# A change to a kernel

A Trainium2 kernel in raw Bass for eight cores. Each change is traced through the code before it is run; then its result is given, and at the end why.

## The inputs

From the reference program:

~~~python
kernel_name = 'mk_metaformer_d2_conv_nchw128_8f74b1'
~~~

The reference program's inputs, by name, type and shape, before any split over the cores:

~~~text
x: float32 [16, 128, 28, 28]
L0_conv_W: float32 [128, 128, 3, 3]
L0_ffn_sigma: float32 [16]
L0_ffn_phi: float32 [4096, 16]
L0_ffn_M_u: float32 [4, 3, 128, 128]
L0_ffn_M_phi_plus: float32 [4, 16, 128, 128]
L0_ffn_M_phi_minus: float32 [4, 16, 128, 128]
L0_ffn_log_weights: float32 [4]
L0_ffn_gumbel: float32 [4]
L1_conv_weights: float32 [128, 128, 3, 3]
L1_conv_bias: float32 [128]
L1_ffn_gate_w: float32 [64, 128]
L1_ffn_gate_b: float32 [64]
L1_ffn_weight1: float32 [64, 129, 512]
L1_ffn_weight2: float32 [64, 513, 128]
~~~

## The kernel

This version passes the check below. Parts that the changes do not touch are left out, as marked.

~~~python
from contextlib import ExitStack
import concourse.bass as bass
from concourse import mybir
F32 = mybir.dt.float32
BF16 = mybir.dt.bfloat16
ALU = mybir.AluOpType
ACT = mybir.ActivationFunctionType
AX_X = mybir.AxisListType.X
CORES = 8
IMAGES = 16
B, C, H, W = IMAGES // CORES, 128, 28, 28
T = H * W
HALF = T // 2
ROWS = H // 2
# ... lines 15 to 18 left out
RG = 32
HOLD_START, HOLD_NORM, HOLD_MAX, HOLD_TURN = 9, 4, 17, 5
STRIPS = 4
STRIP = HALF // STRIPS
GROUPS = 4
PER_GROUP = C // GROUPS
SLOT_SETS = 4
N_OPT, K_F, N_LAG = 4, 16, 3
FRACS = (1, 2, 4, 8)
NF = T // 2
PT, PN = 98, T // 2 // 98
SLOTS = 128 // K_F
MAT_PART = (0, 1, 2, 0, 1, 2, 0, 1)
HAT_PART = (0, 0, 0, 1, 1, 1, 2, 2)
# ... lines 33 to 37 left out
QUAD = 4
CHUNK_QUADS = (13, 12, 12, 12, 13, 12, 12, 12)
# ... lines 40 to 44 left out
YR = 2 * B * 2 * QUAD
E, HID, O = 64, 512, 128
HC = HID // 128
TT, NT = 112, T // 112
EG = E // GROUPS
TE = 4
TSTEPS = EG // TE
# ... lines 52 to 65 left out
class Tile:
    def __init__(self, j, tap, merged):
# ... lines 68 to 70 left out
        self.cols = slice(int(self.dx == 0), W - int(self.dx == 2))
# ... lines 72 to 82 left out
PIECE_STEPS = STEPS // PIECES
# ... lines 84 to 107 left out
def act_runs():
    on = {(t.j, t.tap, g) for tiles in DISTANCE_STEPS[:PIECE_STEPS] for g, t in enumerate(tiles) if t.on_act}
    runs = []
    for j, tap, g in sorted(on):
        if (j, tap, g - 1) not in on:
# ... lines 113 to 115 left out
            runs.append((j, tap, slice(g, stop)))
    return runs
class Mem:
    def __init__(self, nc, ctx, tag):
        self.nc, self.ctx, self.tag = nc, ctx, tag
    def sb(self, name, shape, dt=F32, side="left"):
        return self.ctx.enter_context(self.nc.sbuf_tensor(f"{self.tag}_{name}", shape, dt, side=side))
# ... lines 123 to 128 left out
    def sems(self, names):
        return [self.sem(s) for s in names.split()]
def cols(h):
    return slice(h * HALF, (h + 1) * HALF)
def strip(i):
    return slice(i * STRIP, (i + 1) * STRIP)
def grid(ap):
    return ap.rearrange("p (h w) -> p h w", w=W)
def frame_inner(xpad):
    def inner(q):
        b, h = divmod(q, 2)
        return xpad[:, b, 1 + ROWS * h:1 + ROWS * (h + 1), 1:W + 1]
    return inner
def quarter(x, first=0):
    def at(q):
        b, h = divmod(q, 2)
        return x[:, b, first + h * HALF:first + (h + 1) * HALF]
    return at
def hold_clock(pe, const, bank, n):
    for _ in range(n):
        pe.matmul(bank[:, 0:C], const["mean"][:], const["mean"][:], start=True, stop=True)
class Norm:
    def __init__(self, nc, ctx, tag, const, eps, stat, source, inner, room=None):
        m = Mem(nc, ctx, tag)
        self.const, self.eps, self.stat, self.source, self.inner = const, eps, stat, source, inner
# ... lines 154 to 158 left out
        self.mean_ok, self.centred, self.squared, self.var_ok, self.sd_ok, self.rs_ok, self.spread, self.normed = m.sems(
            "mean_ok centred squared var_ok sd_ok rs_ok spread normed")
    def pe_means(self, pe, image_in=None):
        for q in range(QUARTERS):
            if image_in and q % 2 == 0:
                pe.wait_ge(*image_in[q // 2])
            pe.matmul(self.stat[q][:, 0:HALF], self.const["mean"][:], self.source(q), start=True, stop=True).then_inc(self.mean_ok, 1)
    def pe_variances(self, pe):
        for q in range(QUARTERS):
            pe.wait_ge(self.squared, q + 1)
            for i in range(STRIPS):
                mm = pe.matmul(self.stat[0][RG * q:RG * (q + 1), 0:STRIP], self.const["gather"][:, RG - 1 - i:2 * RG - 1 - i],
                               self.sq[:, q, strip(i)], start=(i == 0), stop=(i == STRIPS - 1))
        mm.then_inc(self.var_ok, 1)
        hold_clock(pe, self.const, self.stat[QUARTERS - 1], HOLD_NORM)
    def pe_spreads(self, pe):
        pe.wait_ge(self.rs_ok, 1)
        for i in range(STRIPS):
            for q in range(QUARTERS):
                rows = slice(RG * q, RG * (q + 1))
                mm = pe.matmul(self.stat[q][:, strip(i)], self.const["spread"][rows, i], self.sd[rows], start=True, stop=True)
                if i == STRIPS - 1:
                    mm.then_inc(self.spread, 1)
# ... lines 182 to 185 left out
    def act_roots(self, act):
        act.wait_ge(self.var_ok, 1)
        act.activation(self.sd, self.stat[0][:, 0:STRIP], ACT.Sqrt, bias=self.const["eps"][:, self.eps:self.eps + 1])\
           .then_inc(self.sd_ok, 1)
    def dve_centre(self, dve):
        for q in range(QUARTERS):
            dve.wait_ge(self.mean_ok, q + 1)
            dve.tensor_tensor(self.inner(q), grid(self.source(q)), grid(self.stat[q][:, 0:HALF]), ALU.subtract).then_inc(self.centred, 1)
    def dve_scale(self, dve):
        for q in range(QUARTERS):
            dve.wait_ge(self.spread, q + 1)
            dve.tensor_tensor(self.inner(q), self.inner(q), grid(self.stat[q][:, 0:HALF]), ALU.mult).then_inc(self.normed, 1)
# ... lines 198 to 200 left out
def layer0_distance(nc, dram, const, gates, x, fp, parts_stored):
    wts, hard, sig = gates["wts"], gates["hard"], gates["sig"]
    with ExitStack() as ctx:
        m = Mem(nc, ctx, "a")
        z = m.sb("z", [128, B, 1 + T + 1])
# ... lines 206 to 209 left out
        signed_sum = m.sb("signed_sum", [128, C])
        edge_sum = m.sb("edge_sum", [RG, C])
        edges = m.sb("edges", [RG, T])
        sides = m.sb("sides", [RG, 4])
        selectors = m.sb("selectors", [128, PER_GROUP * PER_GROUP])
        signed_all = m.sb("signed_all", [128, 1])
        ones = m.sb("ones", [128, C])
        row3 = m.sb("row3", [128, B, T])
        box = m.sb("box", [128, B, T])
        diff = m.sb("diff", [128, SLOT_SETS, GROUPS, B, T])
# ... lines 220 to 225 left out
        phi = m.sb("phi", [PT, 2, PN, RG])
        dft = m.sb("dft", [PT, 2, T])
        norm = Norm(nc, ctx, "an", const, 0, fp, quarter(x), lambda q: grid(quarter(z, 1)(q)))
        strips = dft[:], norm.sq[0:PT].rearrange("p (a h) t -> p a (h t)", a=2)
        acc = m.banks("acc", QUARTERS)
        w_in, ident_in, small_in, cand_in, const_ok, cleared, spread_ok = m.sems(
            "w_in ident_in small_in cand_in const_ok cleared spread_ok")
        x_in = m.sems("x_in0 x_in1")
        step, gate_neg, exp_ok, sig_ok, framed, ones_ok, neg_ok, tables_ok = m.sems(
            "step gate_neg exp_ok sig_ok framed ones_ok neg_ok tables_ok")
        sum_copied, summed, phi_in, signs_ok, constants_ok, constants_taken, act_tile, dve_tile, set_free = m.sems(
            "sum_copied summed phi_in signs_ok constants_ok constants_taken act_tile dve_tile set_free")
        SIGNED, SIGN_SUMS = 1, 2 + GROUPS
        combined, cut = m.sems("combined cut")
        strip_in = m.sems("strip_in0 strip_in1")
        strip_used, edges_ok = m.sems("strip_used edges_ok")
        EDGES_DONE = 9
        block = ctx.enter_context(nc.Block())
        FILTERS = {FILTER_STEP + FILTER_EVERY * i: i for i in range(PN)}
        def image(t):
            return z[:, :, 1:1 + T].rearrange("p b (h w) -> p b h w", w=W)[
# ... lines 247 to 252 left out
        def _(sp):
# ... lines 254 to 257 left out
            sp.dma_start(const["ident"][:], dram["ident"]).then_inc(ident_in, 16)
            sp.dma_start(w[:], dram["w0"]).then_inc(w_in, 16)
            def load_strip(i):
# ... lines 261 to 264 left out
                sp.dma_start(strips[i % 2], dram["dft"][:, :, i]).then_inc(strip_in[i % 2], 16)
            sp.dma_start(phi[:], dram["phi"]).then_inc(phi_in, 16)
            for piece in range(PIECES):
                part = slice(piece * PIECE, (piece + 1) * PIECE)
# ... lines 269 to 271 left out
                if piece == 0:
                    for i in range(PN):
# ... lines 274 to 279 left out
        def _(pool):
            pool.memset(z[:, :, 0:1], 0.0).then_inc(framed, 1)
            pool.memset(z[:, :, T + 1:T + 2], 0.0).then_inc(framed, 1)
# ... lines 283 to 292 left out
        def _(act):
# ... lines 294 to 302 left out
            for n, tiles in enumerate(DISTANCE_STEPS):
                piece, at = divmod(n, PIECE_STEPS)
                if at in CUT_AT:
                    part = CUT_AT[at]
# ... lines 307 to 309 left out
                    act.activation(mpart[:, part], ab[:], ACT.Copy).then_inc(cut, 1)
                if n == SUMS_STEP - 1:
                    act.activation(row3[:], z[:, :, 1:1 + T], ACT.Copy).then_inc(sum_copied, 1)
                if n == SUMS_STEP + 2:
                    act.wait_ge(summed, 2)
                    act.activation(box[:], row3[:], ACT.Copy).then_inc(sum_copied, 1)
# ... lines 316 to 325 left out
        def _(dve):
# ... lines 327 to 331 left out
            dve.memset(const["mean"][:], 1.0 / C).then_inc(const_ok, 1)
            dve.memset(const["eps"][:, 0:1], EPS_C)
            dve.memset(const["eps"][:, 1:2], EPS_T)
            dve.memset(const["gather"][:], 0.0).then_inc(cleared, 1)
            dve.wait_ge(cleared, 1)
            dve.memset(const["gather"][:, RG - 1:RG], 1.0 / C).then_inc(const_ok, 1)
            dve.wait_ge(small_in, 48)
            then(dve.tensor_tensor(soft[:], logw[:], gum[:], ALU.add))
            then(dve.tensor_reduce(col[:, 0:1], soft[:], AX_X, ALU.max))
            dve.tensor_scalar(col[:, 1:2], col[:, 0:1], -1.0, None, ALU.mult).then_inc(gate_neg, 1)
            norm.dve_centre(dve)
            dve.wait_ge(ident_in, 16)
            for q in range(QUARTERS):
                rows = slice(RG * q, RG * (q + 1))
                dve.tensor_copy(const["spread"][rows], const["ident"][rows, RG * q:RG * q + STRIPS, None].to_broadcast([RG, STRIPS, C]))\
                   .then_inc(spread_ok, 1)
            dve.wait_ge(w_in, 16)
            dve.tensor_scalar(neg[:], w[:], -1.0, None, ALU.mult).then_inc(neg_ok, 1)
            norm.dve_invert(dve)
            dve.wait_ge(exp_ok, 1)
            then(dve.tensor_reduce(col[:, 2:3], soft[:], AX_X, ALU.add))
            then(dve.reciprocal(col[:, 3:4], col[:, 2:3]))
            then(dve.tensor_scalar(soft[:], soft[:], col[:, 3:4], None, ALU.mult))
            norm.dve_scale(dve)
            def gate_step(i):
# ... lines 357 to 360 left out
                elif i <= N_OPT:
                    then(dve.tensor_tensor(hard[:, i - 1:i], same[:, i - 1:i], col[:, 5:6], ALU.mult))
                    then(dve.tensor_tensor(col[:, 5:6], col[:, 5:6], hard[:, i - 1:i], ALU.subtract))
                else:
                    then(dve.tensor_tensor(wts[:], hard[:], soft[:], ALU.subtract))
                    then(dve.tensor_tensor(wts[:], wts[:], soft[:], ALU.add))
            def sum_step(i):
                if i < 2:
                    dve.wait_ge(sum_copied, 1)
                    dst = row3[:].rearrange("p b (h w) -> p b h w", w=W)
                    src = z[:, :, 1:1 + T].rearrange("p b (h w) -> p b h w", w=W)
                    to, of = (slice(1, W), slice(0, W - 1)) if i == 0 else (slice(0, W - 1), slice(1, W))
                    to, of = dst[:, :, :, to], src[:, :, :, of]
                else:
                    dve.wait_ge(sum_copied, 2)
                    to, of = (slice(W, T), slice(0, T - W)) if i == 2 else (slice(0, T - W), slice(W, T))
                    to, of = box[:, :, to], row3[:, :, of]
                if i % 2:
                    dve.wait_ge(summed, i)
                dve.tensor_tensor(to, to, of, ALU.add).then_inc(summed, 1)
            def edges_step(i):
                table = edges[:].rearrange("r (h w) -> r h w", w=W)
                taps = const["ident"][0:RG, 0:TAPS].rearrange("r (y x) -> r y x", x=3)
                if i == 0:
                    dve.memset(edges[:], 0.0).then_inc(edges_ok, 1)
                    for k, its in enumerate((taps[:, 0, :], taps[:, 2, :], taps[:, :, 0], taps[:, :, 2])):
                        dve.tensor_reduce(sides[:, k:k + 1], its, AX_X, ALU.add).then_inc(edges_ok, 1)
# ... lines 388 to 395 left out
            def signs_step(g):
                if g == 0:
                    dve.wait_ge(tables_ok, 4)
                    dve.tensor_tensor(signed[:], signed[:], w[:], ALU.mult).then_inc(signs_ok, 1)
                    dve.wait_ge(signs_ok, SIGNED)
                    dve.tensor_scalar(over[:], signed[:], 0.0, None, ALU.max).then_inc(signs_ok, 1)
                dve.tensor_reduce(signed_sum[:, g * PER_GROUP:(g + 1) * PER_GROUP], signed[:, :, :, g], AX_X, ALU.add).then_inc(signs_ok, 1)
            def matrix_step(piece, i):
# ... lines 404 to 408 left out
                if i == 0:
                    v = dve.tensor_scalar(total[:], cand[:, 0], wts[:, 0:1], None, ALU.mult)
                elif i < N_OPT:
                    v = dve.scalar_tensor_tensor(total[:].rearrange("p a c -> p (a c)"), cand[:, i].rearrange("p a c -> p (a c)"),
                                                 wts[:, i:i + 1], total[:].rearrange("p a c -> p (a c)"), ALU.mult, ALU.add)
                elif i == N_OPT:
                    if piece:
                        dve.wait_ge(cut, 3 * piece)
                    dve.tensor_tensor(ab[:, 0], total[:, 0], total[:, 1], ALU.add)
                    v = dve.tensor_tensor(ab[:, 1], total[:, 0], total[:, 1], ALU.subtract)
                else:
                    part = i - N_OPT - 1
                    dve.wait_ge(cut, 3 * piece + part + 1)
                    v = dve.tensor_tensor(ab[:], ab[:], mpart[:, part], ALU.subtract)
# ... lines 423 to 425 left out
            for n, tiles in enumerate(DISTANCE_STEPS):
# ... lines 427 to 432 left out
                for _, g in mine:
# ... lines 434 to 437 left out
                    else:
                        dve.tensor_scalar(tile(n, g), z[:, :, t.dx:t.dx + T], scalar, None, ALU.max).then_inc(dve_tile, 1)
                    done += 1
                    made[g] = done
                for alone, g in mine:
                    if not alone:
# ... lines 444 to 446 left out
                        under = tile(n, g)[:, :, W:T]
                        dve.scalar_tensor_tensor(under, z[:, :, dx:dx + T - W], w[:, t.j, t.merged, g:g + 1], under, ALU.max, ALU.add)\
# ... lines 449 to 458 left out
                if n == EDGES_STEP + 2:
                    dve.wait_ge(constants_ok, 1)
                    dve.tensor_copy(signed_all[:], fp[1][:, 0:1]).then_inc(constants_taken, 1)
                    dve.wait_ge(constants_ok, 2)
                    dve.tensor_copy(edge_sum[:].rearrange("p (g j) -> p j g", g=GROUPS),
                                    fp[2][0:RG, 0:C].rearrange("p (j g) -> p j g", g=GROUPS)).then_inc(constants_taken, 1)
                piece, at = divmod(n, PIECE_STEPS)
                if at in MATRIX_AT:
                    matrix_step(piece, MATRIX_AT[at])
            dve.wait_ge(set_free, STEPS)
            for q in range(1, QUARTERS, 2):
                dve.tensor_scalar(quarter(x)(q), acc[q][:, 0:HALF], signed_all[:, 0:1], None, ALU.add)
        @block.tensor
        def _(pe):
            pe.wait_ge(const_ok, 2)
            hold_clock(pe, const, norm.stat[QUARTERS - 1], HOLD_START)
            norm.pe_means(pe, [(x_in[b], 16) for b in range(B)])
            norm.pe_variances(pe)
            pe.wait_ge(spread_ok, QUARTERS)
            norm.pe_spreads(pe)
            pe.wait_ge(tables_ok, 2)
            acts, dves = 0, 0
            for n, tiles in enumerate(DISTANCE_STEPS):
                if n == EDGES_STEP:
                    pe.wait_ge(ones_ok, 1)
                    pe.wait_ge(signs_ok, SIGN_SUMS)
                    pe.matmul(fp[1][:, 0:1], signed_sum[:], ones[:, 0:1], start=True, stop=True, skip_group_check=True).then_inc(constants_ok, 1)
                    outer = [tap for tap in range(TAPS) if tap != TAPS // 2]
                    for tap in outer:
                        mm = pe.matmul(fp[2][0:RG, 0:C], selectors[:, tap * PER_GROUP:(tap + 1) * PER_GROUP], over[:, :, tap, :],
                                       start=(tap == outer[0]), stop=(tap == outer[-1]), skip_group_check=True)
                    mm.then_inc(constants_ok, 1)
                if n >= EDGES_STEP + 8 and n % 8 == EDGES_STEP % 8 and (n - EDGES_STEP) // 8 - 1 < QUARTERS:
                    q = (n - EDGES_STEP) // 8 - 1
                    b, h = divmod(q, 2)
                    pe.wait_ge(summed, 4)
                    pe.matmul(acc[q][:, 0:HALF], const["ident"][:], quarter(x)(q), start=False, stop=False, skip_group_check=True)
                    pe.matmul(acc[q][:, 0:HALF], ones[:], box[:, b, cols(h)], start=False, stop=False, skip_group_check=True)
                    pe.wait_ge(edges_ok, EDGES_DONE)
                    pe.wait_ge(constants_taken, 2)
                    pe.matmul(acc[q][:, 0:HALF], edge_sum[:], edges[:, cols(h)], start=False, stop=False, skip_group_check=True)
                if n in FILTERS:
                    i = FILTERS[n]
                    pe.wait_ge(phi_in, 16)
                    pe.wait_ge(strip_in[i % 2], 16 * (i // 2 + 1))
                    for g in range(GROUPS):
                        odd, h = divmod(g, 2)
                        mm = pe.matmul(fp[0][RG * g:RG * (g + 1), 0:NF], phi[:, odd, i], strips[i % 2][:, odd, h * NF:(h + 1) * NF],
                                       start=(i == 0), stop=(i == PN - 1), skip_group_check=True)
                    mm.then_inc(strip_used, 1)
                acts += sum(t.on_act for t in tiles)
                dves += sum(not t.on_act for t in tiles) + sum(t.merged is not None for t in tiles)
                pe.wait_ge(act_tile, acts)
                pe.wait_ge(dve_tile, dves)
                for q in range(QUARTERS):
                    b, h = divmod(q, 2)
                    for g, t in enumerate(tiles):
                        r0, r1 = t.rows_of_half(h)
                        at = tile(n, g)[:, b, cols(h)].rearrange("p (h w) -> p h w", w=W)[:, r0:r1, t.cols]
                        to = acc[q][RG * g:RG * (g + 1), 0:HALF].rearrange("p (h w) -> p h w", w=W)[:, r0:r1, t.cols]
                        mm = pe.matmul(to, selectors[:, t.j * PER_GROUP:(t.j + 1) * PER_GROUP], at,
                                       start=(n == 0), stop=(n == STEPS - 1), skip_group_check=True)
                mm.then_inc(set_free, 1)
def chunk_table(tab, n):
    first = sum(CHUNK_QUADS[:n])
    return tab[:, first:first + CHUNK_QUADS[n]]
def spectral_forward(nc, dram, const, gates, sp_, mat, mat_in, tab, tab_out, x, fp, parts_stored):
    PAD = N_LAG - 1
# ... lines 527 to 535 stand in the diff
        hat = m.sb("hat", [128, NF])
        hpart = m.sb("hpart", [128, 3, NF], BF16)
        reach = m.sb("reach", [128, N_OPT])
        turned = m.banks("turned", 2 * B)
        arp = turned
        norm = Norm(nc, ctx, "bn", const, 1, turned, quarter(x), lambda q: grid(quarter(us, PAD)(q)))
# ... lines 542 to 575 stand in the diff
            norm.pe_variances(pe)
            norm.pe_spreads(pe)
# ... lines 578 to 612 stand in the diff
            for part in range(1, 3):
                act.wait_ge(hats_left, part)
                act.activation(hpart[:, part], hat[:], ACT.Copy).then_inc(hats_cut, 1)
# ... lines 616 to 635 stand in the diff
            def then(ins):
                count[0] += 1
                ins.then_inc(step, 1)
                dve.wait_ge(step, count[0])
            dve.tensor_scalar(hat[:], fp[0][:, 0:NF], sig[:, 0:1], None, ALU.mult).then_inc(hat_taken, 1)
            norm.dve_centre(dve)
            for part in range(2):
                dve.wait_ge(hats_cut, part + 1)
                dve.tensor_tensor(hat[:], hat[:], hpart[:, part], ALU.subtract).then_inc(hats_left, 1)
            norm.dve_invert(dve)
            then(dve.memset(sp_["mask"][:], 1.0))
            for i in range(N_OPT):
                v = dve.tensor_reduce(reach[:, i:i + 1], hard[:, 0:i + 1], AX_X, ALU.add)
                if i < N_OPT - 1:
                    v.then_inc(step, 1)
                    count[0] += 1
            then(v)
            norm.dve_scale(dve)
            lo = 0
            for i in reversed(range(N_OPT)):
                hi = T // FRACS[i]
                dve.tensor_scalar(sp_["mask"][:, lo:hi], sp_["mask"][:, lo:hi], reach[:, i:i + 1], None, ALU.mult).then_inc(step, 1)
                count[0] += 1
                lo = hi
            dve.wait_ge(mu_in, 16)
            flat = muw[:].rearrange("p s e -> p (s e)")
            then(dve.tensor_scalar(flat, mu[:, 0].rearrange("p s e -> p (s e)"), wts[:, 0:1], None, ALU.mult))
            for i in range(1, N_OPT):
                v = dve.scalar_tensor_tensor(flat, mu[:, i].rearrange("p s e -> p (s e)"), wts[:, i:i + 1], flat, ALU.mult, ALU.add)
                if i < N_OPT - 1:
                    then(v)
# ... lines 667 to 675 stand in the diff
                dve.tensor_tensor(ar[:, q], arp[q][:, 0:HALF], sp_["mask"][:, cols(h)], ALU.mult).then_inc(ar_masked, 1)
                dve.wait_ge(ar_masked, q + 1)
                dve.tensor_tensor(quarter(x)(q), quarter(x)(q), ar[:, q], ALU.add)
def banks_of(n):
    nq = CHUNK_QUADS[n]
    return [(y, min(GROUPS, nq - GROUPS * y)) for y in range(-(-nq // GROUPS))]
def store_rows(eng, dram, yc, n, y, quads, y_out):
    for f in range(QUAD):
        if quads == 1:
            own = yc[RG * f + f:RG * (f + 1):QUAD, y, 0:C]
        else:
            own = yc[f:RG * quads:QUAD, y, f * C:(f + 1) * C]
        eng.dma_start(dram["yt"][n, y, f, 0:YR // QUAD * quads], own).then_inc(y_out, 16)
def load_rows(eng, dram, ys, n, y_in):
    nq = CHUNK_QUADS[n]
    full = nq // GROUPS
    rows = dram["yt"][n].rearrange("y f (g w r) e -> r (y f g) w e", g=GROUPS, r=2)
    for r in range(2):
        first = r * QUAD * nq
        eng.dma_start(ys[first:first + GROUPS * QUAD * full, n], rows[r, 0:GROUPS * QUAD * full]).then_inc(y_in, 16)
        if nq % GROUPS:
            first += GROUPS * QUAD * full
            eng.dma_start(ys[first:first + QUAD, n], rows[r, GROUPS * QUAD * full::GROUPS]).then_inc(y_in, 16)
def spectral_apply(nc, dram, sp_, mat, mat_in, tab, tab_out, gf1, ys, yc_last, idft, rows_in, late_out, idft_in):
    EQ = 4
    NQ = C // EQ
    GB = 4
    SETS = 2 * CHUNKS
    with ExitStack() as ctx:
        m = Mem(nc, ctx, "bm")
        gf = [m.sb("gf0", [128, 2 * FMAX, C])[:], gf1]
        uc = m.sb("uc", [128, 2, FMAX // QUAD, UC])
        yc = m.sb("yc", [128, YB, 512])
        gp = m.psum("gp", GB)
        yp = m.psum("yp", YB)
        g_made, g_act, g_dve, y_made, y_act, y_dve, applied = m.sems("g_made g_act g_dve y_made y_act y_dve applied")
        uc_in = m.sems("uc_in0 uc_in1")
        uc_copied = m.sem("uc_copied")
        y_out = [m.sem(f"y_out{y}") for y in range(YB)]
        block = ctx.enter_context(nc.Block())
        SPLIT = (1, 3)
        def pieces(n):
            out = []
            for y, quads in banks_of(n):
                for ri in range(2):
                    if quads < GROUPS:
                        out.append((y, quads, ri, slice(0, C), NQ))
                        continue
                    parts = 2 if 2 * y + ri in SPLIT else 1
                    for h in range(parts):
                        out.append((y, quads, ri, slice(h * 512 // parts, (h + 1) * 512 // parts), GB * (len(out) + 1)))
            return out
        def by_column(odd, nf):
            return gf[odd].rearrange("p f e -> p (f e)")[:, 0:2 * nf * C].rearrange("p (e f) -> p e f", f=2 * nf)
        def uses(n, y):
            return sum(1 for i in range(n) if GROUPS * y < CHUNK_QUADS[i])
        def copies(n, y):
            return sum(uses(n, b) for b in range(y % 2, YB, 2)) + y // 2 + 1
        def gather_rows(eng, group):
            for n in ROW_GROUPS[group]:
                for y, _ in banks_of(n):
                    eng.wait_ge(y_out[y], 16 * QUAD * (uses(n, y) + 1))
                load_rows(eng, dram, ys, n, rows_in[group])
        @block.sync
        def _(sp):
            def load_table(n):
# ... lines 742 to 755 left out
            for half, chunks in enumerate((slice(0, CHUNKS // 2), slice(CHUNKS // 2, CHUNKS))):
                sp.dma_start(idft[:, chunks], dram["idft"][:, chunks]).then_inc(idft_in[half], 16)
# ... lines 758 to 764 left out
        def _(pe):
            def make(s, q):
                n, odd = divmod(s, 2)
                nf, f0 = QUAD * CHUNK_QUADS[n], chunk_start(n)
                if s < 2 and q == 0:
                    pe.wait_ge(mat_in[odd], 16 * SLOTS)
# ... lines 771 to 773 left out
                for e in range(EQ):
                    mm = pe.matmul(gp[:, q % GB, e * 2 * nf:(e + 1) * 2 * nf], mat[:, odd, q * EQ + e],
                                   sp_["hats"][:, odd].rearrange("p (r f) -> p r f", r=2)[:, :, f0:f0 + nf],
                                   start=True, stop=True)
                mm.then_inc(g_made, 1)
            def apply(s, y, quads, ri, columns):
                n, odd = divmod(s, 2)
                nf = QUAD * CHUNK_QUADS[n]
                table = uc[:, n % 2].rearrange("c q (t s) -> c q t s", t=2)
                matrices = by_column(odd, nf)
                first, last = columns.start == 0, quads == 1 or columns.stop == 512
                if y == 0 and ri == 0 and first:
# ... lines 786 to 789 left out
                    elif odd == 0:
                        pe.wait_ge(uc_in[n % 2], 16 * (n // 2))
                if odd == 0 and ri == 0 and first and uses(n, y):
                    before = max(i for i in range(n) if GROUPS * y < CHUNK_QUADS[i])
                    pe.wait_ge(y_dve if y % 2 else y_act, copies(before, y))
                for g in range(GROUPS):
                    quad = GROUPS * y + (0 if quads == 1 else g)
                    f = ri * nf + QUAD * quad
                    own = slice(f + g, f + g + 1) if quads == 1 else slice(f, f + QUAD)
                    wide = own.stop - own.start
                    mm = pe.matmul(yp[RG * g:RG * (g + 1), y, columns], table[:, quad, ri, YR // 2 * odd:YR // 2 * odd + YR],
                                   matrices[:, columns.start // wide:columns.stop // wide, own],
                                   start=(odd == 0 and ri == 0), stop=(odd == 1 and ri == 1 and last))
                if ri == 1 and last:
                    if (y, quads) == banks_of(n)[-1]:
                        mm.then_inc(applied, 1)
                    elif odd:
                        mm.then_inc(y_made, 1)
# ... lines 808 to 816 left out
        def take(eng, copy, mine, g_taken, y_taken):
            def matrices(s, q):
                n, odd = divmod(s, 2)
                nf = QUAD * CHUNK_QUADS[n]
                if q == mine:
                    if s == 1:
                        eng.wait_ge(tab_out, 16 * (CHUNKS - 2))
                        eng.wait_ge(uc_copied, 2)
                    if s >= 2:
                        eng.wait_ge(applied, s - 1)
                eng.wait_ge(g_made, s * NQ + q + 1)
                out = by_column(odd, nf)[:, q * EQ:(q + 1) * EQ]
                copy(out, gp[:, q % GB, 0:EQ * 2 * nf].rearrange("p (e f) -> p e f", e=EQ)).then_inc(g_taken, 1)
            def results(n, y, quads):
                last = n == CHUNKS - 1
                if last:
                    eng.wait_ge(g_made, (SETS - 1) * NQ)
                elif uses(n, y):
                    eng.wait_ge(y_out[y], 16 * QUAD * uses(n, y))
                banks = banks_of(n)
                if (y, quads) == banks[-1]:
                    eng.wait_ge(applied, 2 * n + 2)
                else:
                    eng.wait_ge(y_made, sum(len(banks_of(i)) - 1 for i in range(n)) + y + 1)
                wide = 1 if quads == 1 else QUAD
                to, of = (t[:, y, 0:wide * C] for t in (yc_last if last else yc, yp))
                copy(to.rearrange("p (f e) -> p f e", f=wide), of.rearrange("p (e f) -> p f e", f=wide)).then_inc(y_taken, 1)
            for q in range(mine, NQ, 2):
                matrices(0, q)
            for s in range(SETS):
                n, odd = divmod(s, 2)
                mine_left = [(y, quads) for y, quads in banks_of(n) if odd and y % 2 == mine]
# ... lines 849 to 856 left out
        def _(act):
            take(act, lambda o, i: act.activation(o, i, ACT.Copy), 0, g_act, y_act)
# ... lines 859 to 861 left out
def load_experts(eng, dram, w1, w1_in, loads, first=0):
    for i in loads:
        to, of = ((i - n) * W1_STEP for n in (first, 0))
        eng.dma_start(w1[:, to:to + W1_STEP], dram["w1"][:, of:of + W1_STEP]).then_inc(w1_in[i], 16)
def inverse_and_conv(nc, dram, const, mask, x, ys, yc_last, idft, part, rows_in, late_out, idft_in, room, gate, gate_in,
                     w1a, w1b, w1_in, w2a, w2_in):
    with ExitStack() as ctx:
        m = Mem(nc, ctx, "cc")
        xpad = m.sb("xpad", [128, B, HP, WP])
        w = m.sb("w", [128, TAPS, C])
        bias = m.sb("bias", [128, 1])
        inv = m.banks("inv", 2 * B)
        norm = Norm(nc, ctx, "cn", const, 0, m.banks("stat", QUARTERS), quarter(x), frame_inner(xpad), room)
        acc = inv
        inv_ok, masked, last_out, restored, conv_ok, w_in, framed = m.sems("inv_ok masked last_out restored conv_ok w_in framed")
# ... lines 877 to 881 left out
        def _(sp):
            sp.wait_ge(late_out, 16 * QUAD * len(banks_of(last - 1)))
# ... lines 884 to 886 left out
            sp.wait_ge(last_out, 16 * QUAD * len(banks_of(last)))
# ... lines 888 to 903 left out
        def _(pe):
            def back(k, p, n):
                used = 2 * QUAD * CHUNK_QUADS[n]
                return pe.matmul(inv[2 * k + p][:, 0:HALF], ys[0:used, n, B * p + k], idft[0:used, n, p],
                                 start=(n == 0), stop=(n == last))
            for group, chunks in enumerate(ROW_GROUPS):
                pe.wait_ge(rows_in[group], 16 * sum(loads(n) for n in chunks))
                for n in chunks:
                    pe.wait_ge(idft_in[n // (CHUNKS // 2)], 16)
                    for k in range(B):
                        for p in range(2):
                            mm = back(k, p, n)
                            if n == last:
                                mm.then_inc(inv_ok, 1)
# ... lines 918 to 922 left out
            for q in range(QUARTERS):
                b, h = divmod(q, 2)
                pe.wait_ge(norm.normed, 2 * b + 2)
                for tap in range(TAPS):
                    dy, dx = divmod(tap, 3)
                    r0 = h * ROWS + dy
                    mm = pe.matmul(acc[q][:, 0:HALF], w[:, tap], xpad[:, b, r0:r0 + ROWS, dx:dx + W],
                                   start=(tap == 0), stop=(tap == TAPS - 1))
                mm.then_inc(conv_ok, 1)
# ... lines 932 to 936 left out
        def _(dve):
            for k in range(B):
                for p in range(2):
                    dve.wait_ge(inv_ok, 2 * k + p + 1)
                    dve.tensor_tensor(part[:, 2 * k + p], inv[2 * k + p][:, 0:HALF], mask[:, p:T:2], ALU.mult).then_inc(masked, 1)
                for p in range(2):
                    dve.wait_ge(masked, 2 * k + p + 1)
                    dve.tensor_tensor(x[:, k, p:T:2], x[:, k, p:T:2], part[:, 2 * k + p], ALU.add).then_inc(restored, 1)
# ... lines 945 to 948 left out
            for q in range(QUARTERS):
                dve.wait_ge(conv_ok, q + 1)
                dve.scalar_tensor_tensor(quarter(x)(q), acc[q][:, 0:HALF], bias[:, 0:1], quarter(x)(q), ALU.add, ALU.add)
def layer1_route(nc, dram, const, x, probs, px, room, gate, gate_in, w2b, w2_in):
    with ExitStack() as ctx:
        m = Mem(nc, ctx, "cr")
        z = m.sb("z", [128, B, T])
        zt = m.sb("zt", [TT, B, NT, C])
# ... lines 957 to 959 left out
        turned = m.psum("turned", 4)
# ... lines 961 to 963 left out
        norm = Norm(nc, ctx, "ctn", const, 1, [turned[:, q] for q in range(QUARTERS)], quarter(x), lambda q: grid(quarter(z)(q)), room)
        lg, rest = (norm.sq.rearrange("p q t -> p (q t)")[:, i * T:(i + 1) * T] for i in range(2))
        pt = z[0:TT].rearrange("p b t -> p (b t)")[:, 0:NT * B * E].rearrange("p (i e) -> p i e", i=NT)
        logits_ok, biased, neg_ok, exp_ok, step, kept = m.sems("logits_ok biased neg_ok exp_ok step kept")
        turn_ok, turn_taken, summed, px_zero = m.sems("turn_ok turn_taken summed px_zero")
# ... lines 969 to 977 left out
        def _(pool):
            pool.wait_ge(kept, 1)
            pool.memset(px[:], 0.0).then_inc(px_zero, 1)
        @block.tensor
        def _(pe):
# ... lines 983 to 987 left out
            for h in range(2):
                for k in range(B):
                    mm = pe.matmul(lgp[h][E * k:E * (k + 1), 0:HALF], gw, z[:, k, cols(h)], start=True, stop=True)
                mm.then_inc(logits_ok, 1)
            def turn(banks, source):
                for i in range(NT):
                    mm = pe.transpose(turned[0:TT, banks + i // 4, (i % 4) * C:(i % 4 + 1) * C], source[:, i * TT:(i + 1) * TT],
                                      const["ident"][:])
                mm.then_inc(turn_ok, 1)
            for k in range(B):
                turn(2 * k, z[:, k])
            hold_clock(pe, const, sum_p, HOLD_MAX)
            pe.wait_ge(kept, 1)
            pe.wait_ge(turn_taken, 1)
            turn(0, pr[:])
            hold_clock(pe, const, sum_p, HOLD_TURN)
            pe.wait_ge(turn_taken, 3)
            for k in range(B):
                for i in range(NT):
                    mm = pe.matmul(sum_p[:, E * k:E * (k + 1)], zt[:, k, i], pt[:, i, E * k:E * (k + 1)],
                                   start=(i == 0), stop=(i == NT - 1))
            mm.then_inc(summed, 1)
        @block.scalar
        def _(act):
# ... lines 1012 to 1018 left out
            def take(dst, banks, n):
                act.wait_ge(turn_ok, n)
                act.activation(dst[:, 0:4].rearrange("p i c -> p (i c)"), turned[0:TT, banks], ACT.Copy)
                act.activation(dst[:, 4:NT].rearrange("p i c -> p (i c)"), turned[0:TT, banks + 1, 0:(NT - 4) * C], ACT.Copy)\
                   .then_inc(turn_taken, 1)
# ... lines 1024 to 1029 left out
        def _(dve):
# ... lines 1031 to 1040 left out
            dve.tensor_scalar(col[:, 1:2], col[:, 0:1], -1.0, None, ALU.mult).then_inc(neg_ok, 1)
            dve.wait_ge(exp_ok, 1)
            then(dve.reciprocal(col[:, 3:4], col[:, 2:3]))
            then(dve.tensor_scalar(pr[:], pr[:], col[:, 3:4], None, ALU.mult))
# ... lines 1045 to 1048 left out
            dve.tensor_tensor(pr[:], pr[:], rest, ALU.subtract).then_inc(kept, 1)
            dve.wait_ge(summed, 1)
            dve.wait_ge(px_zero, 1)
            for k in range(B):
                dve.tensor_copy(px[:].rearrange("p g e c -> p g (e c)")[:, :, k:k + (EG - 1) * (RG + B) + 1:RG + B],
                                sum_p[:, E * k:E * (k + 1)].rearrange("p (g e) -> p g e", g=GROUPS))
def layer1_experts(nc, dram, const, px, w1a, w1b, w1_in, w2a, w2b, w2_in, probs, x):
    SHIFT = TE * (TSTEPS - 1)
# ... lines 1057 to 1059 left out
    with ExitStack() as ctx:
# ... lines 1061 to 1064 left out
        ht = m.sb("ht", [128, 2, HC, 128 + RG])
# ... lines 1066 to 1071 left out
        b1_in, b2_in, biased, gelu_ok, turn_ok, ht_ok, ht_pad, out_ok, eo_ok, picked, et_ok, sum_ok, added, out = m.sems(
            "b1_in b2_in biased gelu_ok turn_ok ht_ok ht_pad out_ok eo_ok picked et_ok sum_ok added out")
        w1_used, pick_zero, pick_ok = m.sems("w1_used pick_zero pick_ok")
# ... lines 1075 to 1085 left out
        def store(eng, first):
            for q in range(first, QUARTERS, 2):
                eng.wait_ge(added, q + 1)
                eng.dma_start(quarter(dram["out"])(q), quarter(x)(q)).then_inc(out, 16)
# ... lines 1090 to 1104 left out
        def _(pool):
            pool.memset(ht[:, :, :, 128:128 + RG], 0.0).then_inc(ht_pad, 1)
            pool.memset(pick[:], 0.0).then_inc(pick_zero, 1)
            pool.wait_ge(pick_zero, 1)
            for e in range(TE):
                pool.tensor_copy(pick[:, e, SHIFT:].rearrange("p (k g i) -> p k g i", k=B, g=GROUPS)[:, :, :, e],
                                 const["ident"][:].rearrange("p (g i k) -> p k g i", g=GROUPS, k=B)[:, :, :, e]).then_inc(pick_ok, 1)
        @block.tensor
        def _(pe):
            def turn(half):
                pe.wait_ge(gelu_ok, half + 1)
                if half:
                    pe.wait_ge(ht_ok, half)
                for c in range(HC):
                    mm = pe.transpose(tp[:, c * 128:(c + 1) * 128], hid[:, c:HID:HC], const["ident"][:])
                mm.then_inc(turn_ok, 1)
            def own_rows(t):
# ... lines 1122 to 1124 left out
                for e in range(TE):
                    first = SHIFT - TE * t
                    mm = pe.matmul(et_p[:, 0:O], pick[:, e, first:first + B * E], eo[:, t, e * O:(e + 1) * O],
                                   start=(t == 0 and e == 0), stop=(t == TSTEPS - 1 and e == TE - 1))
                if t == TSTEPS - 1:
                    mm.then_inc(picked, 1)
            for e in range(EG):
# ... lines 1132 to 1135 left out
                w1, at = (w1a, e) if e < W1_PARTS[0] else (w1b, e - W1_PARTS[0])
                half, i = divmod(e, EG // 2)
                for g in range(GROUPS):
                    mm = pe.matmul(hp[half][RG * g:RG * (g + 1), :], px[:, g, e], w1[:, at, g], start=(i == 0), stop=(i == EG // 2 - 1))
                if e % W1_STEP == W1_STEP - 1:
                    mm.then_inc(w1_used, 1)
            pe.wait_ge(ht_pad, 1)
            for t in range(TSTEPS):
                half = t // (TSTEPS // 2)
                if t == 1:
                    turn(1)
                pe.wait_ge(ht_ok, half + 1)
                for c in range(HC):
                    weights, there, count = w2(W2_LOADS * t + c // HALF_C, c % HALF_C)
                    pe.wait_ge(there, count)
                    for g in range(GROUPS):
                        first = RG * g + B * TE * t
                        mm = pe.matmul(op[t][RG * g:RG * (g + 1), :], ht[:, half, c, first:first + RG], weights[:, g],
                                       start=(c == 0), stop=(c == HC - 1))
                mm.then_inc(out_ok, 1)
# ... lines 1156 to 1164 left out
        def _(act):
            for half in range(2):
                act.wait_ge(biased, half + 1)
                act.activation(hid[:], hid[:], ACT.Gelu).then_inc(gelu_ok, 1)
                act.wait_ge(turn_ok, half + 1)
                act.activation(ht[:, half, :, 0:128], tp[:].rearrange("p (c k) -> p c k", c=HC), ACT.Copy).then_inc(ht_ok, 1)
            store(act, 1)
        @block.vector
        def _(dve):
            dve.wait_ge(b1_in, 16)
            for half in range(2):
                dve.wait_ge(w1_used, (half + 1) * EG // 2 // W1_STEP)
                if half:
                    dve.wait_ge(turn_ok, half)
                dve.tensor_tensor(hid[:], hp[half][:], b1[:], ALU.add).then_inc(biased, 1)
# ... lines 1180 to 1184 left out
            dve.tensor_tensor(et[:], et_p[:, 0:O], b2[:], ALU.add).then_inc(et_ok, 1)
            for q in range(QUARTERS):
                dve.wait_ge(sum_ok, q + 1)
                dve.tensor_tensor(quarter(x)(q), acc[q][:, 0:HALF], quarter(x)(q), ALU.add).then_inc(added, 1)
def build(nc, dram):
    with ExitStack() as ctx:
        m = Mem(nc, ctx, "k")
        spread = m.sb("spread", [128, QUARTERS * STRIPS, C])[:]
        const = {"ident": m.sb("ident", [128, 128]), "mean": m.sb("mean", [128, 128]), "eps": m.sb("eps", [128, 2]),
                 "gather": m.sb("gather", [128, 2 * RG - 1]), "spread": spread[:, 0:STRIPS]}
        x = m.sb("x", [128, B, T])
        parts_stored, late_out = m.sems("parts_stored late_out")
        rows_in = [m.sem(f"rows_in{i}") for i in range(len(ROW_GROUPS))]
        idft_in = m.sems("idft_in0 idft_in1")
        mat_in = m.sems("mat_in0 mat_in1")
# ... lines 1200 to 1208 left out
        even, odd = (mat[:, s].rearrange("p e d -> p (e d)").bitcast(F32) for s in range(2))
# ... lines 1210 to 1215 left out
        with ExitStack() as hats_ctx:
            mh = Mem(nc, hats_ctx, "h")
            sp_ = {"mask": mask, "hats": mh.sb("hats", [128, 2, T], BF16)}
# ... lines 1219 to 1238 left out
def _transform_tables(np):
# ... lines 1240 to 1243 left out
    fwd = np.stack([re, im], axis=1)
    fwd = fwd.reshape(PN, PT, 2, T).transpose(1, 2, 0, 3)
# ... lines 1246 to 1255 left out
def _layouts(np, x, L0_conv_W, L0_ffn_sigma, L0_ffn_phi, L0_ffn_M_u, L0_ffn_M_phi_plus, L0_ffn_M_phi_minus,
             L0_ffn_log_weights, L0_ffn_gumbel, L1_conv_weights, L1_conv_bias, L1_ffn_gate_w, L1_ffn_gate_b,
             L1_ffn_weight1, L1_ffn_weight2):
    dft, idft = _transform_tables(np)
# ... lines 1260 to 1293 left out
    dram = {k: nc.dram_tensor(f"in_{k}", a.shape, F32, kind="ExternalInput").ap() for k, a in shared.items()}
# ... lines 1295 to 1303 left out
~~~

## The check

Each version is built for the chip and then run in the instruction-level simulator with its race detector on. The run must end, and the outputs must be finite and agree with the reference within bounds. A version can fail by a data race, a semaphore race, a deadlock, NaN or inf, wrong values, a read of memory that it has not written, or a refusal by the build. The simulator fills memory that was never written with NaN and refuses most reads of bytes that still belong to an earlier tile.

## Change 1, to the kernel above

~~~diff
--- before.py
+++ after.py
@@ -527,9 +527,9 @@
     wts, hard, sig = gates["wts"], gates["hard"], gates["sig"]
     with ExitStack() as ctx:
         m = Mem(nc, ctx, "bf")
-        dft = m.sb("dft", [PT, 2, PN, T])
+        dft = m.sb("dft", [PT, 2, 2, PN // 2, 2, NF // 2])
         us = m.sb("us", [128, B, PAD + T])
-        ut = m.sb("ut", [PT, B, 2, PN, C])
+        ut = m.sb("ut", [PT, B, 2, 2, PN // 2, C])
         ar = m.sb("ar", [128, QUARTERS, HALF])
         mu = m.sb("mu", [128, N_OPT, N_LAG, C])
         muw = m.sb("muw", [128, N_LAG, C])
@@ -542,34 +542,45 @@
         fwd = [turned, fp]
         dft_in, mu_in, hat_taken, hats_cut, hats_left, hats_stored, hats_in, step, muw_ok = m.sems(
             "dft_in mu_in hat_taken hats_cut hats_left hats_stored hats_in step muw_ok")
-        turn_ok, turn_taken, ar_ok, ar_masked, fwd_ok, re_ok, im_ok, padded = m.sems(
-            "turn_ok turn_taken ar_ok ar_masked fwd_ok re_ok im_ok padded")
+        turn_ok, turn_taken, ar_ok, ar_masked, fwd_ok, sums_ok, table_ok, padded = m.sems(
+            "turn_ok turn_taken ar_ok ar_masked fwd_ok sums_ok table_ok padded")
         block = ctx.enter_context(nc.Block())
         def columns(k, p, ri, by_i):
             at = tab[:].rearrange("c q (t s b r f) -> c q f t s b r", t=2, s=3, b=B, r=2)[:, :, :, by_i]
             return at[:, :, :, 0:3:2, k, ri] if p == 0 else at[:, :, :, 1:2, k, ri]
-        def bank(k, p, ri):
-            src = fwd[k][2 * p + ri][:, 0:NF].rearrange("c (q f) -> c q f", f=QUAD)
-            return src[:, :, :, None].to_broadcast([128, NF // QUAD, QUAD, 2 if p == 0 else 1])
+        LOW, HIGH = slice(0, NF // QUAD // 2), slice(NF // QUAD // 2, NF // QUAD)
+        def half(k, p, s, ri, flipped):
+            src = fwd[k][2 * p + s][:, ri * NF // 2:(ri + 1) * NF // 2]
+            src = (src[:, ::-1] if flipped else src).rearrange("c (q f) -> c q f", f=QUAD)
+            return src[:, :, :, None].to_broadcast([128, NF // QUAD // 2, QUAD, 2 if p == 0 else 1])
+        def rows_of(i):
+            return slice(PT // 2 * (i % 2), PT // 2 * (i % 2 + 1))
+        def load_transform(eng, p):
+            for i in range(PN):
+                for s in range(2):
+                    eng.dma_start(dft[rows_of(i), p, s, i // 2], dram["dft"][s::2, p, i].rearrange("j (r f) -> j r f", r=2)[:, :, 0:NF // 2])\
+                       .then_inc(dft_in, 16)
         def load_matrices(eng, odd, s):
             eng.dma_start(mat[s:128:SLOTS, odd].rearrange("k (q e) d -> k q (e d)", q=SLOTS),
                           dram["mat_parts"][:, :, MAT_PART[s], odd].rearrange("q k c -> k q c")).then_inc(mat_in[odd], 16)
         @block.sync
         def _(sp):
+            load_transform(sp, 0)
             sp.dma_start(mu[:], dram["mu"]).then_inc(mu_in, 16)
-            sp.dma_start(dft[:], dram["dft"]).then_inc(dft_in, 16)
-            for s in range(SLOTS // 2):
-                load_matrices(sp, 0, s)
-            for s in range(SLOTS // 2):
-                load_matrices(sp, 1, s)
-                load_matrices(sp, 1, s + SLOTS // 2)
-            sp.wait_ge(re_ok, 2 * B)
-            sp.wait_ge(im_ok, 2 * B)
+            for odd in range(2):
+                for s in range(SLOTS // 2 + 2 * odd):
+                    load_matrices(sp, odd, s)
+            sp.wait_ge(table_ok, 2 * B)
             for n in range(2, CHUNKS):
                 sp.dma_start(dram["utab"][n, :, 0:CHUNK_QUADS[n]], chunk_table(tab, n)).then_inc(tab_out, 16)
         @block.gpsimd
         def _(pool):
             pool.memset(us[:, :, 0:PAD], 0.0).then_inc(padded, 1)
+            pool.wait_ge(hats_stored, 16)
+            parts = dram["hat_parts"].rearrange("(g r) h f -> h r g f", r=RG)
+            for s in range(SLOTS):
+                pool.dma_start(sp_["hats"][s:128:SLOTS].rearrange("k a (h f) -> k (a h) f", h=2), parts[HAT_PART[s], 0:K_F]).then_inc(hats_in, 16)
+            pool.wait_ge(hats_in, 16 * SLOTS)
         @block.tensor
         def _(pe):
             norm.pe_means(pe)
@@ -578,35 +589,35 @@
             pe.wait_ge(padded, 1)
             for k in range(B):
                 pe.wait_ge(norm.normed, QUARTERS)
-                for odd in range(2):
-                    for i in range(PN):
-                        first = PAD + odd + 2 * PT * i
-                        mm = pe.transpose(turned[2 * k + odd][0:PT, i * C:(i + 1) * C], us[:, k, first:first + 2 * PT - 1:2],
-                                          const["ident"][:])
+                for p in range(2):
+                    for s in range(2):
+                        for c in range(PN // 2):
+                            first = PAD + 4 * PT * c + 2 * s + p
+                            at = (2 * s + c) * C
+                            mm = pe.transpose(turned[2 * k + p][0:PT, at:at + C], us[:, k, first:first + 4 * PT - 3:4], const["ident"][:])
                     mm.then_inc(turn_ok, 1)
             pe.wait_ge(turn_taken, 2 * B)
-            pe.wait_ge(dft_in, 16)
+            pe.wait_ge(dft_in, 16 * 4 * PN)
             for k in range(B):
                 if k == 1:
                     pe.wait_ge(hat_taken, 1)
                 for p in range(2):
-                    for ri in range(2):
-                        for i in range(PN):
-                            mm = pe.matmul(fwd[k][2 * p + ri][:, 0:NF], ut[:, k, p, i], dft[:, p, i, ri * NF:(ri + 1) * NF],
-                                           start=(i == 0), stop=(i == PN - 1))
-                        mm.then_inc(fwd_ok, 1)
+                    for s in range(2):
+                        for c in range(PN // 2):
+                            mm = pe.matmul(fwd[k][2 * p + s][:, 0:NF], ut[:, k, p, s, c], dft[:, p, s, c].rearrange("t r f -> t (r f)"),
+                                           start=(c == 0), stop=(c == PN // 2 - 1))
+                    mm.then_inc(fwd_ok, 1)
             pe.wait_ge(muw_ok, 1)
             for q in range(QUARTERS):
                 k, h = divmod(q, 2)
-                pe.wait_ge(im_ok if q % 2 else re_ok, q // 2 + 1)
+                pe.wait_ge(sums_ok, q // 2 + 1)
                 for s in range(N_LAG):
                     mm = pe.matmul(arp[q][:, 0:HALF], muw[:, s, :], us[:, k, PAD - s + h * HALF:PAD - s + (h + 1) * HALF],
                                    start=(s == 0), stop=(s == N_LAG - 1))
                 mm.then_inc(ar_ok, 1)
         @block.scalar
         def _(act):
-            for s in range(SLOTS // 2, SLOTS):
-                load_matrices(act, 0, s)
+            load_transform(act, 1)
             act.wait_ge(hat_taken, 1)
             act.activation(hpart[:, 0], hat[:], ACT.Copy).then_inc(hats_cut, 1)
             norm.act_squares(act)
@@ -616,20 +627,19 @@
             norm.act_roots(act)
             act.wait_ge(hats_cut, 3)
             act.dma_start(dram["hat_parts"], hpart[:]).then_inc(hats_stored, 16)
+            for s in range(SLOTS // 2, SLOTS):
+                load_matrices(act, 0, s)
             for n in range(2 * B):
-                k, odd = divmod(n, 2)
+                k, p = divmod(n, 2)
                 act.wait_ge(turn_ok, n + 1)
-                act.activation(ut[:, k, odd].rearrange("p i c -> p (i c)"), turned[n][0:PT, :], ACT.Copy).then_inc(turn_taken, 1)
-            act.wait_ge(hats_stored, 16)
-            parts = dram["hat_parts"].rearrange("(g r) h f -> h r g f", r=RG)
-            for s in range(SLOTS):
-                act.dma_start(sp_["hats"][s:128:SLOTS].rearrange("k a (h f) -> k (a h) f", h=2), parts[HAT_PART[s], 0:K_F]).then_inc(hats_in, 16)
+                act.activation(ut[:, k, p].rearrange("t s i c -> t (s i c)"), turned[n][0:PT, :], ACT.Copy).then_inc(turn_taken, 1)
+            for s in range(SLOTS - 2, SLOTS):
+                load_matrices(act, 1, s)
             for k in range(B):
                 for p in range(2):
-                    act.wait_ge(fwd_ok, 4 * k + 2 * p + 1)
-                    act.activation(columns(k, p, 0, 0), bank(k, p, 0), ACT.Copy)
-                    act.activation(columns(k, p, 1, 1), bank(k, p, 0), ACT.Copy).then_inc(re_ok, 1)
-            act.wait_ge(hats_in, 16 * SLOTS)
+                    act.wait_ge(sums_ok, 2 * k + p + 1)
+                    act.activation(columns(k, p, 1, 1), columns(k, p, 0, 0), ACT.Copy)
+                    act.activation(columns(k, p, 1, 0), columns(k, p, 0, 1), ACT.Copy, scale=-1.0).then_inc(table_ok, 1)
         @block.vector
         def _(dve):
             count = [0]
@@ -667,9 +677,16 @@
             v.then_inc(muw_ok, 1)
             for k in range(B):
                 for p in range(2):
-                    dve.wait_ge(fwd_ok, 4 * k + 2 * p + 2)
-                    dve.tensor_copy(columns(k, p, 1, 0), bank(k, p, 1))
-                    dve.tensor_scalar(columns(k, p, 0, 1), bank(k, p, 1), -1.0, None, ALU.mult).then_inc(im_ok, 1)
+                    dve.wait_ge(fwd_ok, 2 * k + p + 1)
+                    for ri in range(2):
+                        to = columns(k, p, ri, 0)
+                        dve.tensor_tensor(to[:, LOW], half(k, p, 0, ri, False), half(k, p, 1, ri, False), ALU.add)
+                        if p == 0 and ri == 0:
+                            first, less = half(k, p, 0, 0, True), half(k, p, 1, 0, True)
+                        else:
+                            first, less = (half(k, p, s, 1 if p == 0 else 1 - ri, True) for s in (1, 0))
+                        v = dve.tensor_tensor(to[:, HIGH], first, less, ALU.subtract)
+                    v.then_inc(sums_ok, 1)
             for q in range(QUARTERS):
                 k, h = divmod(q, 2)
                 dve.wait_ge(ar_ok, q + 1)
~~~

### Trace

1. Hunks in the diff's order.
- Buffers: `dft` becomes `[98, 2, 2, 2, 2, 196]` and `ut` becomes `[98, 2, 2, 2, 2, 128]`.
- Names: `re_ok` and `im_ok` become `sums_ok` and `table_ok`. `bank` becomes `half`, with `LOW` and `HIGH`. `rows_of` and `load_transform` are new.
- SP: loads the p=0 transform, then `mu`, then matrices, and waits on `table_ok`.
- Pool: takes over the hats loads (`hats_stored`, `hats_in`).
- PE: transposes with step 4, then forward matmuls into `fwd[k][2 * p + s]`. `fwd_ok` now counts per (k, p), and the `ar` matmuls wait on `sums_ok`.
- ACT: loads the p=1 transform first, loads some matrices later, and builds the second half of the table from the first.
- DVE: four `tensor_tensor` per (k, p) write `tab`, then increment `sums_ok`.

2. Space: `dft` per partition goes from 2·4·784·4 = 25088 bytes to 2·2·2·2·196·4 = 12544. `ut` stays at 8192. No pressure is added.

3. Does `load_transform` fill every byte of `dft`? For i=0, s=0, rows 0:49 and c=0 receive `dram["dft"][0::2, p, 0]`, a shape of [49, 2, 196]. For i=1 the rows are 49:98 with c=0, and for i=3 they are 49:98 with c=1. All (p, s, c) are covered. That is 8 DMAs on each of SP and ACT, 16·16 = 256 increments, equal to `16 * 4 * PN`. Waiting for the full total is sound even with two queues on one semaphore.

4. Do the rows agree with the transposes? From `fwd.reshape(PN, PT, 2, T)`, row j of piece i is time 2(98i+j)+p. With j=2m+s and i=2c+h, that is 392c+4(49h+m)+2s+p. The transpose starts at `PAD + 4 * PT * c + 2 * s + p` and steps by 4 for 98 elements, so the two match. The last one starts at 2+392+3 = 397 and its slice ends at 786, the width of `us`. The bank offsets `(2 * s + c) * C` are 0, 128, 256 and 384, which fill one 512-column bank. `ut[:, k, p]` flattens in the same order.

5. PE counts: `turn_ok` rises once per (k, p), four in all, against ACT's `n + 1`. `fwd_ok` also rises four times, against DVE's `2 * k + p + 1`. The matmul's moving operand is 392 wide with its halves at 0 and 196, as `half` reads them. For k=1 the banks are `fp`, guarded by `hat_taken`.

6. May the `ar` matmuls overwrite banks too early? q=0 and q=1 use `turned[0]` and `turned[1]`, read by DVE at (0, 0), and wait for `sums_ok` 1. q=2 and q=3 wait for 2, after (0, 1). DVE is a strict FIFO and the increment sits on its fourth instruction. This order holds.

7. Matrices: even is SP s=0..3 and ACT 4..7. Odd is SP 0..5 and ACT 6..7. Each `mat_in` reaches 128 = `16 * SLOTS`. Who else held `mat` earlier is in lines left out.

8. Hats on Pool: `pool.wait_ge(hats_stored, 16)` follows ACT's store to `hat_parts`. Eight loads give 128, waited for at the end. The removed ACT wait has this replacement, and no cycle appears.

9. Is the split arithmetic plausible? The flip pairs index 196+j with 195−j. The signs p=0 (re0−re1, im1−im0) and p=1 (im1−im0, re1−re0) equal (−i)^(2s+p) times a conjugate. That fits frequencies (f+½)/1568 with a negative exponent. The lines that define `re` and `im` are left out, so this is consistent but not proved.

10. Shapes on DVE: `to[:, LOW]` is [128, 49, 4, 2] for p=0, and `half` has the same shape. That is three free dimensions, the same rank as before.

11. Are these DVE operands legal? `dve.tensor_tensor(to[:, LOW], half(k, p, 0, ri, False), half(k, p, 1, ri, False), ALU.add)` takes both inputs from `fwd`, that is, from PSUM. The Trainium skill's PSUM page allows a VectorE instruction at most one tensor input from PSUM, and says the second reads as zeros with no error on the chip. Every printed `tensor_tensor` elsewhere with a PSUM input pairs it with SBUF. So on the chip this is wrong: the sums lose S1. Whether the builder refuses it or the simulator models it is not shown. The finding stays open as H or F.

12. Which columns of `tab` are written before ACT reads them? `columns(k, p, ri, by_i)` picks t=by_i and r=ri. The old code wrote (ri, by_i) = (0,0) re and (1,1) re on ACT, and (1,0) im and (0,1) −im on DVE. The new DVE uses `to = columns(k, p, ri, 0)`, so it writes (0,0) and (1,0) only.

13. ACT then runs `act.activation(columns(k, p, 1, 1), columns(k, p, 0, 0), ACT.Copy)`, which is right: the source was written and ordered by `sums_ok`. Next comes `act.activation(columns(k, p, 1, 0), columns(k, p, 0, 1), ACT.Copy, scale=-1.0)`. Its source is (0,1) and its destination is (1,0).

14. Does anything write (0,1) first? For k=0, p=0 the only earlier writes to `tab` printed in this function are (0,0), (1,0) and (1,1). The r=0 elements of t=1 have no writer in this or any later trip, up to k=1, p=1. The direction is reversed: (0,1) should hold the negated im, but it is the source. The line reads bytes never written as `tab`, and overwrites DVE's good im with them. The allocation of `tab` is in lines left out, so those bytes are either unwritten (NaN) or left from an earlier tensor. No printed line fills them with the right data.

15. The damage goes on. SP stores these columns to `dram["utab"]` after `table_ok`, and PE uses the table in `spectral_apply`. If the read were not stopped, NaN or wrong numbers would reach the output.

16. Weighing. The reversed ACT copy is certain on every schedule, and is met at the first (k, p) once `sums_ok` is 1. The paired PSUM inputs come earlier in the flow, but whether they are refused at build is unknown. No race or deadlock was found. The forecast is that the run stops on the read of `columns(k, p, 0, 1)`, which nothing has written. A build refusal over the two PSUM inputs is the main alternative, and NaN is next.

Verdict before the run: it reads memory that it has not written, or goes out of bounds (chance of passing: 3 in 100).

### Result

The version was refused by the build.

~~~text
AssertionError: tensor_tensor: in0 and in1 cannot both be in PSUM; an instruction reads at most one non-scalar input from PSUM (copy one to SBUF first)
  line 1316, in kernel: build(nc, dram)
  line 1239, in build: spectral_forward(nc, dram, const, gates, sp_, mat, mat_in, tab, tab_out, x, fp, parts_stored)
  line 643, in spectral_forward: @block.vector
  line 683, in _: dve.tensor_tensor(to[:, LOW], half(k, p, 0, ri, False), half(k, p, 1, ri, False), ALU.add)
~~~

## Trying a fix

Step 11 already found this fault: the message names `in0` and `in1` of the LOW `tensor_tensor` on line 683, both `half` views of `fwd` banks. The HIGH subtraction repeats the slip; one operand of each must first reach SBUF. Steps 12 to 14 found the reversed ACT copy, also mended.

~~~diff
--- before.py
+++ after.py
@@ -640,5 +640,5 @@
                     act.wait_ge(sums_ok, 2 * k + p + 1)
                     act.activation(columns(k, p, 1, 1), columns(k, p, 0, 0), ACT.Copy)
-                    act.activation(columns(k, p, 1, 0), columns(k, p, 0, 1), ACT.Copy, scale=-1.0).then_inc(table_ok, 1)
+                    act.activation(columns(k, p, 0, 1), columns(k, p, 1, 0), ACT.Copy, scale=-1.0).then_inc(table_ok, 1)
         @block.vector
         def _(dve):
@@ -681,10 +681,12 @@
                     for ri in range(2):
                         to = columns(k, p, ri, 0)
-                        dve.tensor_tensor(to[:, LOW], half(k, p, 0, ri, False), half(k, p, 1, ri, False), ALU.add)
+                        then(dve.tensor_copy(to[:, LOW], half(k, p, 1, ri, False)))
+                        dve.tensor_tensor(to[:, LOW], half(k, p, 0, ri, False), to[:, LOW], ALU.add)
                         if p == 0 and ri == 0:
                             first, less = half(k, p, 0, 0, True), half(k, p, 1, 0, True)
                         else:
                             first, less = (half(k, p, s, 1 if p == 0 else 1 - ri, True) for s in (1, 0))
-                        v = dve.tensor_tensor(to[:, HIGH], first, less, ALU.subtract)
+                        then(dve.tensor_copy(to[:, HIGH], less))
+                        v = dve.tensor_tensor(to[:, HIGH], first, to[:, HIGH], ALU.subtract)
                     v.then_inc(sums_ok, 1)
             for q in range(QUARTERS):
~~~

Each `tensor_tensor` now has one PSUM input and one in `tab`, copied there and waited for through `then`, whose `step` only DVE counts. No buffer is added, and `sums_ok` still rises once per (k, p). The ACT copy now reads what DVE wrote and fills the missing columns. The remaining risks are the reversed slice in `half`, the sign convention in the left-out transform table, and the `tab` type; none looks likely to fail. Chance of passing: 78 in 100.

The patched version passed the check.

The run confirms the build takes the new operands and the outputs agree with the reference; the patched version was not run on a chip. The patch cures the fault. It adds sixteen DVE copies, each followed by a wait, which the read after it needs. ACT could copy one bank to a new SBUF buffer instead. The ACT hunk was not tested alone.

## Why change 1 failed

The deciding rule is on the Trainium skill's PSUM page and in the builder's own assertion: a VectorE instruction takes at most one tensor input from PSUM. Before the change the lines kept it, since `tensor_copy` and `tensor_scalar` each read one bank.

By the printed lines, the reversed ACT copy breaks a second rule: a source must be given its data before it is read.

On a chip. The build refuses this version, so no program exists and nothing reaches a chip.

The trace in hindsight. Step 11 found the cause and then left it "open as H or F", on the ground that "Whether the builder refuses it or the simulator models it is not shown". Step 16 ranked a simulated read above it. The printed check says that each version is built first and run after, and names a refusal by the build among the failures. Such a refusal comes before any read can happen, and the PSUM page rules this operand pair out, so it should have ranked first.

Steps 12 to 14 were right by the printed lines that the second ACT copy is reversed, but the failing version was never run, so that read was never made. The patched version writes `columns(k, p, 0, 1)` from `columns(k, p, 1, 0)`. Whether the reversed copy alone would have shown as a read of unwritten memory, as NaN or as wrong values is not settled: the allocation of `tab` is left out, and no run tested it.

Step 9 called the split arithmetic consistent but not proved. The passing run bears it out within the check's bounds.

To carry over. When a change adds a VectorE instruction with two tensor inputs, or moves an input of one, trace each input through its helper to its memory: at most one tensor input may be in PSUM. Rank an operand that the builder refuses ahead of any fault that needs the program to run.
